# A change to a kernel

A Trainium2 kernel in Tile for eight cores. Each change is traced through the code before it is run; then its result is given, and at the end why.

## The inputs

From the reference program:

~~~python
kernel_name = 'mk_cond_resid_d2_seqx_r8_b22b8f'
~~~

The reference program's inputs, by name, type and shape, before any split over the cores:

~~~text
x: bfloat16 [32, 128, 128]
fside_Bx1x1024x16_0: bfloat16 [32, 1, 128, 16]
cond_1024: bfloat16 [32, 128]
L0_cond_W: bfloat16 [128, 128]
L0_cond_fc_bias: bfloat16 [128]
L1_cond_gate_w: bfloat16 [384, 4]
L1_cond_gate_b: bfloat16 [4]
L1_cond_time_w: bfloat16 [128, 8]
L1_cond_time_b: bfloat16 [8]
L1_cond_ew1: bfloat16 [4, 128, 512]
L1_cond_eb1: bfloat16 [4, 512]
L1_cond_ew2: bfloat16 [4, 512, 128]
L1_cond_eb2: bfloat16 [4, 128]
L1_cond_sw1: bfloat16 [128, 512]
L1_cond_sb1: bfloat16 [512]
L1_cond_sw2: bfloat16 [512, 128]
L1_cond_sb2: bfloat16 [128]
~~~

## The kernel

This version passes the check below.

~~~python
import numpy as np
import ml_dtypes
import concourse.bass as bass
import concourse.tile as tile
from concourse import mybir
from concourse.libnrt import (
    PhysicalAddress,
    get_dma_mask_from_physical,
    logical_to_physical_core_id,
)
ACT = mybir.ActivationFunctionType
OP = mybir.AluOpType
AX = mybir.AxisListType
ENG = mybir.EngineType
BF = mybir.dt.bfloat16
F32 = mybir.dt.float32
U32 = mybir.dt.uint32
B = 4
L = 128
D = 128
E = 4
H = 512
NC = 4
R = 16
T = B * L
LH = 42
WB = H + NC
W2 = H + 128 + 2
ACT_BIAS = ((1, 1), (2, 1))
NFULL, NHP, NWP = 128.0, 86.0, 86.0
PAD = -1.0e38
WARM = 4
HF = L // 2
def input_shard_spec():
    core = ("core_a", "core_b", "hbm")
    return {
        "x": (core, None, None),
        "fside_Bx1x1024x16_0": (core, None, None, None),
        "cond_1024": (core, None),
    }
def _token_masks():
    c = np.ones((128, E), np.float32)
    c[LH : 2 * LH, 1] = 0.0
    c[0:LH, 2] = 0.0
    c = np.concatenate([c[0::2], c[1::2]])
    return c.astype(ml_dtypes.bfloat16)
def _batch_constants():
    c = np.zeros((5, B, L), np.float32)
    for b in range(B):
        c[b, b, :] = 1.0
    c[4] = 1.0
    return c.reshape(5, B * L).astype(ml_dtypes.bfloat16)
def kernel(tc: tile.TileContext, ins: dict, outs: list) -> None:
    nc = tc.nc
    out = outs[0]
    x, fs, cond = ins["x"], ins["fside_Bx1x1024x16_0"], ins["cond_1024"]
    g = lambda n: ins["L1_cond_" + n]
    cs_d = nc.inline_tensor(_token_masks(), name="token_masks")
    cr_d = nc.inline_tensor(_batch_constants(), name="consts_batch")
    with (
        tc.sbuf_pool(name="w", bufs=1) as wp,
        tc.psum_pool(name="ps", bufs=1) as pp,
    ):
        def S(shape, dt, name):
            return wp.tile(shape, dt, name=name)
        def P(shape, dt, name, tag="big"):
            return pp.tile(shape, dt, name=name, tag=tag, bufs={"big": 4, "a": 3, "small": 1}[tag])
        x_sb = S([128, 4, 128], BF, "x_sb")
        v_sb = S([128, 128], BF, "v_sb")
        v4 = S([128, B, 128], BF, "v4")
        w_sb = S([128, 128], BF, "w_sb")
        ident = S([128, 128], BF, "ident")
        warm = S([128, 512], BF, "warm")
        lh_aug = S([128, 128], BF, "lh_aug")
        rh_aug = S([128, B, L], BF, "rh_aug")
        cs = S([128, E], BF, "cs")
        sel0 = S([128, 128], BF, "sel0")
        sb1b = S([128, NC], BF, "sb1b")
        sb1 = S([128, NC], F32, "sb1")
        sw1 = S([128, H], BF, "sw1")
        sw2 = S([128, NC, D], BF, "sw2")
        ew1 = S([128, E, WB], BF, "ew1")
        ew2 = S([128, E, W2], BF, "ew2")
        misc = S([128, D], BF, "misc")
        gw = S([128, 3, E], BF, "gw")
        gb = S([128, E], BF, "gb")
        tw = S([128, 2 * E], BF, "tw")
        tb1 = S([128, 2 * E], F32, "tb1")
        one8 = S([128, 2 * E], F32, "one8")
        gn = S([128, 3, E], F32, "gn")
        tb = S([128, 2 * E], BF, "tb")
        ones = S([128, 128], F32, "ones")
        one0 = S([128, 128], F32, "one0")
        sft8 = S([128, B, 8], F32, "sft8")
        pgs = S([128, B, 8], F32, "pgs")
        rhf = rh_aug[:].rearrange("q b l -> q (b l)")
        with tc.manual_schedule(engines={ENG.PE, ENG.Activation, ENG.DVE, ENG.Pool, ENG.SP}):
            nc.vector.memset(v4[:], 0.0)
            nc.vector.memset(lh_aug[64:128, :], 0.0)
            nc.vector.memset(warm[:], 0.0)
            nc.vector.memset(v_sb[:, B * R:128], 0.0)
            nc.vector.memset(rhf[64:128, :], 0.0)
            nc.vector.memset(sel0[:], 0.0)
            nc.vector.memset(sel0[0:1, :], 1.0)
            nc.vector.memset(misc[:], 0.0)
            nc.vector.memset(ones[:], 1.0)
            nc.vector.memset(one0[:], 0.0)
            nc.vector.memset(one0[0:1, :], 1.0)
            nc.vector.memset(sft8[:], PAD)
            nc.vector.memset(pgs[:], 0.0)
            nc.vector.memset(ew2[:, :, H:W2], 0.0)
            nc.vector.memset(gn[:, 0, :], 1.0 / NFULL)
            nc.vector.memset(gn[:, 1, :], 1.0 / NHP)
            nc.vector.memset(gn[:, 2, :], 1.0 / NWP)
            nc.vector.memset(one8[:, 0:E], 1.0)
            nc.vector.memset(one8[:, E:2 * E], 0.0)
            nc.gpsimd.memset(ident[:], 1.0)
            nc.gpsimd.affine_select(out=ident[:], in_=ident[:], pattern=[[-1, 128]], compare_op=OP.is_equal,
                                    fill=0.0, base=0, channel_multiplier=1)
            dg = S([128, 2], F32, "dg")
            nc.scalar.activation(dg[:, 0:1], warm[:, 0:1], ACT.Gelu)
            v_diag = bass.AP(v4.tensor, v4[:].offset, [list(v4[:].ap[0]), [128 + R, B], [1, R]])
            nc.sync.dma_start(out=x_sb[:], in_=x[:, :, :].flatten().rearrange("(p j i) -> p j i", p=128, j=4))
            nc.scalar.dma_start(out=w_sb[:], in_=ins["L0_cond_W"][:, :])
            nc.scalar.dma_start(out=tb[:], in_=g("time_b")[:].unsqueeze(0).to_broadcast([128, 2 * E]))
            nc.sync.dma_start(out=v_diag, in_=fs[:, 0, :, :].rearrange("b i r -> i b r"))
            nc.sync.dma_start(out=lh_aug[68:69, :], in_=ins["L0_cond_fc_bias"][:].unsqueeze(0))
            nc.sync.dma_start(out=gw[:], in_=g("gate_w")[:, :].rearrange("(c p) e -> p c e", p=128))
            nc.sync.dma_start(out=sw1[:], in_=g("sw1")[:, :])
            nc.sync.dma_start(out=sb1b[:], in_=g("sb1")[:].rearrange("(p c) -> p c", c=NC))
            nc.sync.dma_start(out=sw2[:], in_=g("sw2")[:, :].rearrange("(p c) d -> p c d", c=NC))
            nc.sync.dma_start(out=ew1[:, :, H:WB], in_=g("eb1")[:, :].rearrange("e (p c) -> p e c", c=NC))
            nc.sync.dma_start(out=ew1[:, :, 0:H], in_=g("ew1")[:, :, :].rearrange("e d h -> d e h"))
            nc.sync.dma_start(out=ew2[:, :, 0:H], in_=g("ew2")[:, :, :].rearrange("e (p c) d -> p e (c d)", c=NC))
            nc.gpsimd.dma_start(out=lh_aug[64:68, :], in_=cond[:, :])
            nc.gpsimd.dma_start(out=rhf[64:69, :], in_=cr_d[:, :])
            nc.gpsimd.dma_start(out=tw[:], in_=g("time_w")[:, :])
            nc.gpsimd.dma_start(out=gb[:], in_=g("gate_b")[:].unsqueeze(0).to_broadcast([128, E]))
            nc.gpsimd.dma_start(out=misc[0:1, :], in_=g("sb2")[:].unsqueeze(0))
            wm_ps = P([128, 512], F32, "wm_ps", "a")
            def busy(n, wm_ps=wm_ps):
                nc.tensor.matmul(wm_ps[:, 0:n], warm[:, 0:128], warm[:, 0:n], start=True, stop=True)
            for _ in range(WARM):
                busy(512)
            xT = S([128, T], BF, "xT")
            xTv = xT[:].rearrange("i (b t p h) -> i h t b p", b=B, t=2, h=2)
            xp = [P([128, 2, 128], BF, f"xp{h}") for h in range(2)]
            for j in range(4):
                nc.tensor.transpose(xp[j // 2][:, j % 2, :], x_sb[:, j, :], ident[:])
            nc.vector.tensor_copy(v_sb[:, 0:B * R].rearrange("i (b r) -> i b r", b=B), v_diag)
            for h in range(2):
                bs = slice(2 * h, 2 * h + 2)
                ph = slice(64 * h, 64 * h + 64)
                nc.vector.tensor_copy(xTv[:, 0, :, bs, :], xp[0][:, :, ph].rearrange("i t (b p) -> i t b p", b=2))
                nc.scalar.copy(xTv[:, 1, :, bs, :], xp[1][:, :, ph].rearrange("i t (b p) -> i t b p", b=2))
            sm_ps = P([128, 256], BF, "sm_ps", "a")
            nc.tensor.transpose(sm_ps[:, 128:256], w_sb[:], ident[:])
            nc.tensor.transpose(sm_ps[:, 0:128], v_sb[:], ident[:])
            wT = S([128, 128], BF, "wT")
            busy(256)
            nc.scalar.copy(wT[:], sm_ps[:, 128:256])
            nc.scalar.copy(lh_aug[0:64, :], sm_ps[0:64, 0:128])
            x1T = S([128, T], BF, "x1T")
            sp = P([128, 128], F32, "sp", "small")
            condT = sp[:, 0:4]
            mod_ps = sp[:, 24:24 + 2 * E * B].rearrange("p (b e) -> p b e", b=B)
            lg_ps = sp[:, 56:56 + 8 * B]
            yps = []
            z_ps = [P([128, L], F32, f"z1_ps{b}") for b in range(B)]
            zv = lambda b: z_ps[b][:]
            for b in range(B):
                nc.tensor.matmul(zv(b), v4[:, b, :], xT[:, b * L:(b + 1) * L], start=True, stop=True, skip_group_check=True)
            for b in range(B):
                if b % 2 == 0:
                    nc.vector.tensor_scalar(rh_aug[0:64, b, :], z_ps[b][0:64, :], 1.0 / (L * R), None, OP.mult)
                else:
                    nc.scalar.mul(rh_aug[0:64, b, :], z_ps[b][0:64, :], 1.0 / (L * R))
            for h in range(2):
                y_ps = P([128, 256], F32, f"y_ps{h}", "a")
                nc.tensor.matmul(y_ps[:], wT[:], xT[:, h * 256:(h + 1) * 256], start=True, stop=False)
                yps.append(y_ps)
                if h == 0:
                    nc.tensor.matmul(condT, lh_aug[:], ident[:, 64:68], start=True, stop=True)
            sig = S([128, B], F32, "sig")
            nc.scalar.activation(sig[:], condT, ACT.Tanh, scale=0.5)
            for h in range(2):
                sl = slice(h * 256, (h + 1) * 256)
                nc.tensor.matmul(yps[h][:], lh_aug[:], rhf[:, sl], start=False, stop=True)
            gl = []
            for h in range(2):
                gl.append(S([128, 256], BF, f"gl{h}"))
                nc.scalar.activation(gl[h][:], yps[h][:], ACT.Gelu)
            nc.scalar.activation(dg[:, 1:2], warm[:, 0:1], ACT.Gelu_apprx_tanh)
            nc.scalar.dma_start(out=cs[:], in_=cs_d[:, :])
            nc.scalar.dma_start(out=ew2[0:1, :, H:H + D], in_=g("eb2")[:, :].unsqueeze(0))
            fill_ps = P([128, 512], F32, "fill_ps", "a")
            busy(256, fill_ps)
            G = S([128, E, 4], F32, "G")
            gs = S([128, 3, E], F32, "gs")
            nc.gpsimd.tensor_tensor(gs[:], gw[:], gn[:], OP.mult)
            nc.gpsimd.tensor_tensor(G[:, :, 0:2], gs[:, 1:3, :].rearrange("p c e -> p e c"),
                                    gs[:, 0, :].unsqueeze(2).to_broadcast([128, E, 2]), OP.add)
            nc.gpsimd.tensor_tensor(G[:, :, 2:4], G[:, :, 0:1].to_broadcast([128, E, 2]),
                                    gs[:, 2, :].unsqueeze(2).to_broadcast([128, E, 2]), OP.add)
            nc.gpsimd.tensor_tensor(tb1[:], tb[:], one8[:], OP.add)
            silu = S([128, B], F32, "silu")
            nc.vector.scalar_tensor_tensor(silu[:], sig[:], 1.0, condT, OP.add, OP.mult)
            pm = S([128, B, 2 * E], F32, "pm")
            nc.vector.scalar_tensor_tensor(pm[:], silu[:].unsqueeze(2).to_broadcast([128, B, 2 * E]), 0.5,
                                           tw[:].unsqueeze(1).to_broadcast([128, B, 2 * E]), OP.mult, OP.mult)
            nc.tensor.matmul(mod_ps.rearrange("p b e -> p (b e)"), ones[:], pm[:].rearrange("p b e -> p (b e)"), start=True, stop=True)
            busy(512, fill_ps)
            nc.gpsimd.tensor_copy(sb1[:], sb1b[:])
            m1 = S([128, B, 2 * E], F32, "m1")
            for h in range(2):
                sl = slice(h * 256, (h + 1) * 256)
                nc.vector.tensor_tensor(x1T[:, sl], gl[h][:], xT[:, sl], OP.add)
            nc.vector.tensor_tensor(m1[:], mod_ps, tb1[:].unsqueeze(1).to_broadcast([128, B, 2 * E]), OP.add)
            segs = S([128, 4, B], F32, "segs")
            gbs = S([128, B, E], F32, "gbs")
            Gs = S([128, B, E, 4], F32, "Gs")
            x1p = x1T[:].rearrange("d (b t q) -> d b t q", b=B, t=2)
            x1s = x1p[:, :, :, 0:HF - 1].rearrange("d b t (s q) -> d b s t q", s=3)
            def segments(h):
                bs = slice(2 * h, 2 * h + 2)
                nc.vector.tensor_reduce(segs[:, 0:3, bs].rearrange("d s b -> d b s"), x1s[:, bs, :, :, :], AX.XY, OP.add)
            segments(0)
            nc.gpsimd.tensor_tensor(Gs[:], G[:].unsqueeze(1).to_broadcast([128, B, E, 4]),
                                    m1[:, :, 0:E].unsqueeze(3).to_broadcast([128, B, E, 4]), OP.mult)
            segments(1)
            nc.gpsimd.tensor_tensor(segs[:, 3, :], x1p[:, :, 0, HF - 1], x1p[:, :, 1, HF - 1], OP.add)
            nc.gpsimd.tensor_tensor(gbs[:], m1[:, :, 0:E], gb[:].unsqueeze(1).to_broadcast([128, B, E]), OP.mult)
            nc.gpsimd.tensor_tensor(sft8[:, :, 0:4], gbs[:], m1[:, :, E:2 * E], OP.add)
            pg = S([128, B, E, 4], F32, "pg")
            nc.vector.tensor_tensor(pg[:], segs[:].rearrange("d s b -> d b s").unsqueeze(2).to_broadcast([128, B, E, 4]), Gs[:], OP.mult)
            nc.vector.tensor_reduce(pgs[:, :, 0:4], pg[:], AX.X, OP.add)
            s_ps = P([128, B, D], F32, "s_ps", "a")
            def residual():
                for b in range(B):
                    nc.tensor.matmul(s_ps[:, b, :], x1T[:, b * L:(b + 1) * L], ident[:], start=(b == 0), stop=False, skip_group_check=True)
            hs = S([128, NC, T], BF, "hs")
            sw1v = sw1[:].rearrange("d (p c) -> d c p", c=NC)
            def shared1(c):
                h_ps = P([128, T], F32, "h_ps")
                nc.tensor.matmul(h_ps[:], sw1v[:, c, :], x1T[:], start=True, stop=True)
                return h_ps
            def shared_act(c, h_ps):
                nc.scalar.activation(hs[:, c, :], h_ps[:], ACT.Gelu_apprx_tanh, bias=sb1[:, c:c + 1])
            hps = [shared1(c) for c in range(NC - 1)]
            nc.tensor.matmul(lg_ps, one0[:], sft8[:].rearrange("p b e -> p (b e)"), start=True, stop=False)
            nc.tensor.matmul(lg_ps, ones[:], pgs[:].rearrange("p b e -> p (b e)"), start=False, stop=True)
            hps.append(shared1(NC - 1))
            residual()
            for c in range(NC):
                shared_act(c, hps[c])
            z8 = lg_ps.rearrange("p (b e) -> p b e", b=B)
            vmax = S([128, B, 8], F32, "vmax")
            idx = S([128, B, 8], U32, "idx")
            def top(b):
                nc.vector.max(vmax[:, b, :], z8[:, b, :])
            def top_index(b):
                nc.vector.max_index(idx[:, b, :], vmax[:, b, :], z8[:, b, :])
            for b in range(B):
                top(b)
                if b == 2:
                    top_index(0)
            touch = S([128, 2], BF, "touch")
            nc.vector.tensor_copy(touch[:], ew1[:, 0, H - 1:H + 1])
            df = S([128, B, E], F32, "df")
            nc.gpsimd.tensor_tensor(df[:], vmax[:, :, 0:4], vmax[:, :, 0:1].to_broadcast([128, B, E]), OP.subtract)
            th = S([128, B, E], F32, "th")
            nc.scalar.activation(th[:], df[:], ACT.Tanh, scale=0.5)
            def shared2(c):
                for b in range(B):
                    nc.tensor.matmul(s_ps[:, b, :], hs[:, c, b * L:(b + 1) * L], sw2[:, c, :], start=False, stop=(c == NC - 1), skip_group_check=True)
            why = "max_index over four gate logits followed by -1e38 padding: the top two are below four"
            ew1f = ew1[:].rearrange("d e h -> d (e h)")
            ew2f = ew2[:].rearrange("p e c -> p (e c)")
            w1s, w2s, hp, bsel = {}, {}, {}, {}
            def load_index(eng, b0, b1):
                _, vals = nc.values_load_multi_w_load_instructions(
                    idx[0:1, b0:b1, 0:2], engines={eng}, min_val=0, max_val=3, skip_runtime_bounds_check_because=why)
                return {(b, k): vals[2 * (b - b0) + k] for b in range(b0, b1) for k in range(2)}
            def fetch1(b, k):
                if (b, k) in ACT_BIAS:
                    bsel[b, k] = S([128, NC], F32, f"bsel{b}{k}")
                    nc.vector.tensor_copy(bsel[b, k][:], ew1f[:, bass.ds(ev[b, k] * WB + H, NC)])
            def fetch2(b, k, eng, regs):
                w2s[b, k] = w2b[b][:, k, :]
                eng.tensor_copy(w2s[b, k], ew2f[:, bass.ds(regs[b, k] * W2, W2)])
            wk = S([128, B, 2], F32, "wk")
            wm = S([128, B, 2], F32, "wm")
            w2b = [S([128, 2, W2], BF, f"w2s{b}") for b in range(B)]
            def token_weight(b):
                nc.vector.tensor_tensor(wm[:, b, :], wk[:, b, :], w2b[b][:, :, H + D], OP.mult)
            def up(b, k):
                pe_bias = (b, k) not in ACT_BIAS
                p_ps = P([128, NC, L], F32, "p_ps")
                base = qv[b, k] * WB
                if pe_bias:
                    nc.tensor.matmul(p_ps[:], ident[:], ew1f[:, bass.ds(base + H, NC)].unsqueeze(2).to_broadcast([128, NC, L]), start=True, stop=False, skip_group_check=True)
                for c in range(NC):
                    nc.tensor.matmul(p_ps[:, c, :], ew1f[:, bass.ds(base + c, 128, step=NC)], x1T[:, b * L:(b + 1) * L],
                                     start=(c == 0 and not pe_bias), stop=(c == NC - 1), skip_group_check=True)
                hp[b, k] = S([128, NC, L], BF, f"hp{b}{k}")
                if pe_bias:
                    nc.scalar.activation(hp[b, k][:], p_ps[:], ACT.Gelu_apprx_tanh)
                else:
                    for c in range(NC):
                        nc.scalar.activation(hp[b, k][:, c, :], p_ps[:, c, :], ACT.Gelu_apprx_tanh, bias=bsel[b, k][:, c:c + 1])
            def yv(b, k):
                return y_ps[(2 * b + k) % 4][:, (2 * b + k) // 4, :]
            def down(b, k):
                nc.tensor.matmul(yv(b, k), sel0[:], w2s[b, k][:, H:H + D], start=True, stop=False, skip_group_check=True)
                for c in range(NC):
                    nc.tensor.matmul(yv(b, k), hp[b, k][:, c, :], w2s[b, k][:, c * D:(c + 1) * D], start=False,
                                     stop=(c == NC - 1), skip_group_check=True)
            ev = {}
            pv = load_index(ENG.Pool, 0, 1)
            s_sb = S([128, B, D], F32, "s_sb")
            def s_copy(b0, b1):
                nc.scalar.copy(s_sb[:, b0:b1, :], s_ps[:, b0:b1, :])
            shared2(0)
            shared2(1)
            qv = load_index(ENG.PE, 0, 1)
            for b in range(B):
                nc.tensor.matmul(s_ps[:, b, :], sel0[:], misc[:], start=False, stop=False, skip_group_check=True)
            for c in range(2, NC - 1):
                shared2(c)
            fetch1(0, 0)
            fetch1(0, 1)
            den = S([128, B, E], F32, "den")
            for b in range(1, B):
                top_index(b)
            nc.vector.tensor_scalar(den[:], th[:], -1.0, 1.0, OP.mult, OP.add)
            ev.update(load_index(ENG.DVE, 0, B))
            up(0, 0)
            shared2(NC - 1)
            s_copy(0, 4)
            up(0, 1)
            qv.update(load_index(ENG.PE, 1, B))
            y_tags = ("a", "a", "small", "a")
            y_ps = [P([128, 2, D], F32, f"yy_ps{i}", t) for i, t in enumerate(y_tags)]
            nc.gpsimd.tensor_copy(ew2[:, :, H + D], cs[:])
            fetch2(0, 0, nc.gpsimd, pv)
            fetch2(0, 1, nc.gpsimd, pv)
            pv.update(load_index(ENG.Pool, 1, B))
            fetch2(1, 0, nc.gpsimd, pv)
            fetch2(1, 1, nc.gpsimd, pv)
            fetch2(2, 0, nc.gpsimd, pv)
            fetch2(2, 1, nc.gpsimd, pv)
            fetch2(3, 0, nc.gpsimd, pv)
            nc.vector.reciprocal(den[:], den[:])
            fetch1(1, 0)
            ex = S([128, B, E], F32, "ex")
            nc.vector.scalar_tensor_tensor(ex[:], th[:], 1.0, den[:], OP.add, OP.mult)
            fetch1(1, 1)
            zs = S([128, B], F32, "zs")
            nc.vector.tensor_reduce(zs[:], ex[:], AX.X, OP.add)
            e12 = S([128, B], F32, "e12")
            nc.vector.tensor_tensor(e12[:], ex[:, :, 0], ex[:, :, 1], OP.add)
            fetch1(2, 0)
            nc.vector.scalar_tensor_tensor(zs[:], zs[:], 1e-8, e12[:], OP.mult, OP.add)
            fetch1(2, 1)
            nc.vector.reciprocal(zs[:], zs[:])
            nc.vector.tensor_tensor(wk[:], ex[:, :, 0:2], zs[:].unsqueeze(2).to_broadcast([128, B, 2]), OP.mult)
            gat = [S([HF, 8, 2 * D], BF, f"gather{b}") for b in range(B)]
            o_sb = [S([HF, 2 * D], BF, f"o_sb{b}") for b in range(B)]
            t_sb = [S([128, D], F32, f"t_sb{b}") for b in range(B)]
            def finish(b, k, halves=(0, 1)):
                if k == 0:
                    nc.vector.scalar_tensor_tensor(t_sb[b][:], yv(b, 0), wm[:, b, 0:1], s_sb[:, b, :], OP.mult, OP.add)
                else:
                    for t in halves:
                        ps = slice(t * HF, (t + 1) * HF)
                        nc.vector.scalar_tensor_tensor(o_sb[b][:, t * D:(t + 1) * D], yv(b, 1)[ps, :], wm[ps, b, 1:2],
                                                       t_sb[b][ps, :], OP.mult, OP.add)
            def tail(b, k):
                down(b, k)
                finish(b, k)
            up(1, 0)
            fetch1(3, 0)
            token_weight(0)
            fetch1(3, 1)
            tail(0, 0)
            up(1, 1)
            tail(0, 1)
            up(2, 0)
            token_weight(1)
            tail(1, 0)
            up(2, 1)
            tail(1, 1)
            up(3, 0)
            fetch2(3, 1, nc.vector, ev)
            token_weight(2)
            tail(2, 0)
            up(3, 1)
            token_weight(3)
            down(2, 1)
            finish(2, 1, (0,))
            tail(3, 0)
            down(3, 1)
            finish(2, 1, (1,))
            finish(3, 1)
        phys_of = {n4: [logical_to_physical_core_id(lg, n4, trn_type="TRN2") for lg in range(128)] for n4 in (0, 1)}
        outw = out[:, :, :].rearrange("(r b) (q t) d -> b q r (t d)", b=B, t=2)
        gats = [gat[b][:] for b in range(B)]
        with tc.collective(replica_groups=[list(range(8))], shared_outs=gats, sems=B) as cc:
            for arm in tc.SwitchCoreId([ENG.Pool, ENG.SP]):
                ph = phys_of[arm.node_id_4 & 1]
                rank = arm.logical % 8
                lg0 = arm.logical % 128
                root = ph[lg0 - rank]
                mask = lambda r: get_dma_mask_from_physical(ph[lg0 - rank + r], root)
                if rank == 0:
                    total = sum(mask(r).bit_count() for r in range(1, 8))
                    cc.wait_entry_barrier(synchronizes=gats)
                    for b in range(B):
                        nc.gpsimd.dma_start(out=outw[b, :, 0, :], in_=o_sb[b][:])
                    for b in range(B):
                        cc.wait_inc(cc.sems[b], total, acquire=[gats[b]])
                        nc.sync.dma_start(out=outw[b, :, 1:8, :], in_=gat[b][:, 1:8, :])
                else:
                    pa = PhysicalAddress.from_phys(root)
                    for b in range(B):
                        cc.remote_dma(gat[b][:, rank, :], o_sb[b][:], remote_sem=cc.sems[b],
                                      pid=pa.pnc, routing_id=pa.rid, dma_engine_mask=mask(rank))
~~~

## The check

Each version is built for the chip and then run in the instruction-level simulator with its race detector on. The run must end, and the outputs must be finite and agree with the reference within bounds. A version can fail by a data race, a semaphore race, a deadlock, NaN or inf, wrong values, a read of memory that it has not written, or a refusal by the build. The simulator fills memory that was never written with NaN and refuses most reads of bytes that still belong to an earlier tile. Tile gives a tile its slot at its first write; tiles of one tag take their slots in the order in which the code first writes them, while other ready work may be reordered; a deadlock over slots is found when the kernel is built.

## Change 1, to the kernel above

~~~diff
--- before.py
+++ after.py
@@ -26,7 +26,8 @@
 LH = 42
 WB = H + NC
 W2 = H + 128 + 2
-ACT_BIAS = ((1, 1), (2, 1))
+ACT_BIAS = ((1, 0), (2, 1))
+DVE_BIAS = ((0, 1), (1, 1), (2, 0))
 NFULL, NHP, NWP = 128.0, 86.0, 86.0
 PAD = -1.0e38
 WARM = 4
@@ -251,7 +252,7 @@
             nc.tensor.matmul(lg_ps, ones[:], pgs[:].rearrange("p b e -> p (b e)"), start=False, stop=True)
             hps.append(shared1(NC - 1))
             residual()
-            for c in range(NC):
+            for c in range(NC - 1):
                 shared_act(c, hps[c])
             z8 = lg_ps.rearrange("p (b e) -> p b e", b=B)
             vmax = S([128, B, 8], F32, "vmax")
@@ -270,6 +271,7 @@
             nc.gpsimd.tensor_tensor(df[:], vmax[:, :, 0:4], vmax[:, :, 0:1].to_broadcast([128, B, E]), OP.subtract)
             th = S([128, B, E], F32, "th")
             nc.scalar.activation(th[:], df[:], ACT.Tanh, scale=0.5)
+            shared_act(NC - 1, hps[NC - 1])
             def shared2(c):
                 for b in range(B):
                     nc.tensor.matmul(s_ps[:, b, :], hs[:, c, b * L:(b + 1) * L], sw2[:, c, :], start=False, stop=(c == NC - 1), skip_group_check=True)
@@ -281,10 +283,9 @@
                 _, vals = nc.values_load_multi_w_load_instructions(
                     idx[0:1, b0:b1, 0:2], engines={eng}, min_val=0, max_val=3, skip_runtime_bounds_check_because=why)
                 return {(b, k): vals[2 * (b - b0) + k] for b in range(b0, b1) for k in range(2)}
-            def fetch1(b, k):
-                if (b, k) in ACT_BIAS:
-                    bsel[b, k] = S([128, NC], F32, f"bsel{b}{k}")
-                    nc.vector.tensor_copy(bsel[b, k][:], ew1f[:, bass.ds(ev[b, k] * WB + H, NC)])
+            def fetch_bias(b, k):
+                bsel[b, k] = S([128, NC], F32, f"bsel{b}{k}")
+                nc.vector.tensor_copy(bsel[b, k][:], ew1f[:, bass.ds(ev[b, k] * WB + H, NC)])
             def fetch2(b, k, eng, regs):
                 w2s[b, k] = w2b[b][:, k, :]
                 eng.tensor_copy(w2s[b, k], ew2f[:, bass.ds(regs[b, k] * W2, W2)])
@@ -293,17 +294,24 @@
             w2b = [S([128, 2, W2], BF, f"w2s{b}") for b in range(B)]
             def token_weight(b):
                 nc.vector.tensor_tensor(wm[:, b, :], wk[:, b, :], w2b[b][:, :, H + D], OP.mult)
+            p_of = {}
             def up(b, k):
-                pe_bias = (b, k) not in ACT_BIAS
-                p_ps = P([128, NC, L], F32, "p_ps")
+                pe_bias = (b, k) not in ACT_BIAS + DVE_BIAS
+                p_ps = p_of[b, k] = P([128, NC, L], F32, "p_ps")
                 base = qv[b, k] * WB
                 if pe_bias:
                     nc.tensor.matmul(p_ps[:], ident[:], ew1f[:, bass.ds(base + H, NC)].unsqueeze(2).to_broadcast([128, NC, L]), start=True, stop=False, skip_group_check=True)
                 for c in range(NC):
                     nc.tensor.matmul(p_ps[:, c, :], ew1f[:, bass.ds(base + c, 128, step=NC)], x1T[:, b * L:(b + 1) * L],
                                      start=(c == 0 and not pe_bias), stop=(c == NC - 1), skip_group_check=True)
+            def bias_sum(b, k):
+                p_ps = p_of[b, k]
+                p_of[b, k] = S([128, NC, L], F32, f"pb{b}{k}")
+                nc.vector.tensor_tensor(p_of[b, k][:], p_ps[:], ew1f[:, bass.ds(ev[b, k] * WB + H, NC)].unsqueeze(2).to_broadcast([128, NC, L]), OP.add)
+            def up_act(b, k):
+                p_ps = p_of[b, k]
                 hp[b, k] = S([128, NC, L], BF, f"hp{b}{k}")
-                if pe_bias:
+                if (b, k) not in ACT_BIAS:
                     nc.scalar.activation(hp[b, k][:], p_ps[:], ACT.Gelu_apprx_tanh)
                 else:
                     for c in range(NC):
@@ -315,57 +323,11 @@
                 for c in range(NC):
                     nc.tensor.matmul(yv(b, k), hp[b, k][:, c, :], w2s[b, k][:, c * D:(c + 1) * D], start=False,
                                      stop=(c == NC - 1), skip_group_check=True)
-            ev = {}
-            pv = load_index(ENG.Pool, 0, 1)
             s_sb = S([128, B, D], F32, "s_sb")
             def s_copy(b0, b1):
                 nc.scalar.copy(s_sb[:, b0:b1, :], s_ps[:, b0:b1, :])
-            shared2(0)
-            shared2(1)
-            qv = load_index(ENG.PE, 0, 1)
-            for b in range(B):
-                nc.tensor.matmul(s_ps[:, b, :], sel0[:], misc[:], start=False, stop=False, skip_group_check=True)
-            for c in range(2, NC - 1):
-                shared2(c)
-            fetch1(0, 0)
-            fetch1(0, 1)
-            den = S([128, B, E], F32, "den")
-            for b in range(1, B):
-                top_index(b)
-            nc.vector.tensor_scalar(den[:], th[:], -1.0, 1.0, OP.mult, OP.add)
-            ev.update(load_index(ENG.DVE, 0, B))
-            up(0, 0)
-            shared2(NC - 1)
-            s_copy(0, 4)
-            up(0, 1)
-            qv.update(load_index(ENG.PE, 1, B))
-            y_tags = ("a", "a", "small", "a")
-            y_ps = [P([128, 2, D], F32, f"yy_ps{i}", t) for i, t in enumerate(y_tags)]
-            nc.gpsimd.tensor_copy(ew2[:, :, H + D], cs[:])
-            fetch2(0, 0, nc.gpsimd, pv)
-            fetch2(0, 1, nc.gpsimd, pv)
-            pv.update(load_index(ENG.Pool, 1, B))
-            fetch2(1, 0, nc.gpsimd, pv)
-            fetch2(1, 1, nc.gpsimd, pv)
-            fetch2(2, 0, nc.gpsimd, pv)
-            fetch2(2, 1, nc.gpsimd, pv)
-            fetch2(3, 0, nc.gpsimd, pv)
-            nc.vector.reciprocal(den[:], den[:])
-            fetch1(1, 0)
-            ex = S([128, B, E], F32, "ex")
-            nc.vector.scalar_tensor_tensor(ex[:], th[:], 1.0, den[:], OP.add, OP.mult)
-            fetch1(1, 1)
-            zs = S([128, B], F32, "zs")
-            nc.vector.tensor_reduce(zs[:], ex[:], AX.X, OP.add)
-            e12 = S([128, B], F32, "e12")
-            nc.vector.tensor_tensor(e12[:], ex[:, :, 0], ex[:, :, 1], OP.add)
-            fetch1(2, 0)
-            nc.vector.scalar_tensor_tensor(zs[:], zs[:], 1e-8, e12[:], OP.mult, OP.add)
-            fetch1(2, 1)
-            nc.vector.reciprocal(zs[:], zs[:])
-            nc.vector.tensor_tensor(wk[:], ex[:, :, 0:2], zs[:].unsqueeze(2).to_broadcast([128, B, 2]), OP.mult)
+            o_sb = [S([HF, 2 * D], BF, f"o_sb{b}") for b in range(B)]
             gat = [S([HF, 8, 2 * D], BF, f"gather{b}") for b in range(B)]
-            o_sb = [S([HF, 2 * D], BF, f"o_sb{b}") for b in range(B)]
             t_sb = [S([128, D], F32, f"t_sb{b}") for b in range(B)]
             def finish(b, k, halves=(0, 1)):
                 if k == 0:
@@ -375,32 +337,84 @@
                         ps = slice(t * HF, (t + 1) * HF)
                         nc.vector.scalar_tensor_tensor(o_sb[b][:, t * D:(t + 1) * D], yv(b, 1)[ps, :], wm[ps, b, 1:2],
                                                        t_sb[b][ps, :], OP.mult, OP.add)
-            def tail(b, k):
-                down(b, k)
-                finish(b, k)
+            pv = load_index(ENG.Pool, 0, 1)
+            shared2(0)
+            nc.tensor.matmul(fill_ps[:, 0:2], ident[:], ew1[:, 0, H - 1:H + 1], start=True, stop=True)
+            shared2(1)
+            qv = load_index(ENG.PE, 0, 1)
+            up(0, 0)
+            shared2(2)
+            up(0, 1)
+            for b in range(B):
+                nc.tensor.matmul(s_ps[:, b, :], sel0[:], misc[:], start=False, stop=False, skip_group_check=True)
+            shared2(3)
+            qv.update(load_index(ENG.PE, 1, B))
+            y_tags = ("a", "a", "small", "a")
+            y_ps = [P([128, 2, D], F32, f"yy_ps{i}", t) for i, t in enumerate(y_tags)]
+            nc.gpsimd.tensor_copy(ew2[:, :, H + D], cs[:])
+            den = S([128, B, E], F32, "den")
+            ex = S([128, B, E], F32, "ex")
+            zs = S([128, B], F32, "zs")
+            e12 = S([128, B], F32, "e12")
+            for b in range(1, B):
+                top_index(b)
+            nc.vector.tensor_scalar(den[:], th[:], -1.0, 1.0, OP.mult, OP.add)
+            ev = load_index(ENG.DVE, 0, B)
+            fetch2(0, 0, nc.gpsimd, pv)
+            fetch2(0, 1, nc.gpsimd, pv)
+            pv.update(load_index(ENG.Pool, 1, B))
+            fetch2(1, 0, nc.gpsimd, pv)
+            fetch2(1, 1, nc.gpsimd, pv)
+            fetch2(2, 0, nc.gpsimd, pv)
+            fetch2(2, 1, nc.gpsimd, pv)
+            nc.vector.reciprocal(den[:], den[:])
+            fetch_bias(1, 0)
+            fetch_bias(2, 1)
+            nc.vector.scalar_tensor_tensor(ex[:], th[:], 1.0, den[:], OP.add, OP.mult)
+            up_act(0, 0)
+            bias_sum(0, 1)
+            s_copy(0, 4)
+            up_act(0, 1)
             up(1, 0)
-            fetch1(3, 0)
+            up_act(1, 0)
+            nc.vector.tensor_reduce(zs[:], ex[:], AX.X, OP.add)
+            nc.vector.tensor_tensor(e12[:], ex[:, :, 0], ex[:, :, 1], OP.add)
+            up(1, 1)
+            bias_sum(1, 1)
+            up_act(1, 1)
+            nc.vector.scalar_tensor_tensor(zs[:], zs[:], 1e-8, e12[:], OP.mult, OP.add)
+            down(0, 0)
+            fetch2(3, 0, nc.vector, ev)
+            nc.vector.reciprocal(zs[:], zs[:])
+            up(2, 0)
+            bias_sum(2, 0)
+            up_act(2, 0)
+            nc.vector.tensor_tensor(wk[:], ex[:, :, 0:2], zs[:].unsqueeze(2).to_broadcast([128, B, 2]), OP.mult)
+            down(0, 1)
+            fetch2(3, 1, nc.vector, ev)
             token_weight(0)
-            fetch1(3, 1)
-            tail(0, 0)
-            up(1, 1)
-            tail(0, 1)
-            up(2, 0)
+            up(2, 1)
+            up_act(2, 1)
+            finish(0, 0)
+            finish(0, 1)
             token_weight(1)
-            tail(1, 0)
-            up(2, 1)
-            tail(1, 1)
+            down(1, 0)
+            finish(1, 0)
             up(3, 0)
-            fetch2(3, 1, nc.vector, ev)
+            up_act(3, 0)
+            down(1, 1)
+            finish(1, 1)
             token_weight(2)
-            tail(2, 0)
+            token_weight(3)
             up(3, 1)
-            token_weight(3)
+            up_act(3, 1)
+            down(2, 0)
+            finish(2, 0)
             down(2, 1)
-            finish(2, 1, (0,))
-            tail(3, 0)
+            finish(2, 1)
+            down(3, 0)
+            finish(3, 0)
             down(3, 1)
-            finish(2, 1, (1,))
             finish(3, 1)
         phys_of = {n4: [logical_to_physical_core_id(lg, n4, trn_type="TRN2") for lg in range(128)] for n4 in (0, 1)}
         outw = out[:, :, :].rearrange("(r b) (q t) d -> b q r (t d)", b=B, t=2)
~~~

### Trace

1. The diff, hunk by hunk.
- Constants: `ACT_BIAS` becomes `((1, 0), (2, 1))`, and `DVE_BIAS` is new.
- Shared experts: `shared_act` now runs for c = 0..2 first, and `shared_act(NC - 1, ...)` follows the `th` activation (ACT queue, `hs`, fourth `h_ps`).
- `fetch1` becomes `fetch_bias`, without the membership test.
- `up` splits into `up` (PE), `bias_sum` (DVE, new SBUF tiles `pb..`) and `up_act` (ACT). `p_of` is a Python dict.
- The old sequence of index loads, fetches, bias fetches and softmax steps is removed. `o_sb` moves above `gat`.
- A new sequence takes its place. It holds a matmul into `fill_ps`, the index loads `pv`, `qv`, `ev` in new places, the `top_index` loop for b = 1..3 in a new place, `fetch2(3, 0, ...)` on DVE, and `down`/`finish` in a new order.

2. The delayed `shared_act(3)`. The tanh into `th` waits on Pool's `df`, which waits on DVE's `vmax`. Those come from `lg_ps`, whose matmuls PE issues before `shared1(3)`. None of them needs `hs[:, 3]`. `shared2(3)` is written after `shared_act(3)`, so its data is there. No cycle.

3. Tag "big", four slots. After `h_ps` 0..3 come p(0,0), p(0,1), p(1,0), p(1,1), p(2,0), p(2,1), p(3,0), p(3,1). Which release does each need?
- p(0,0), p(0,1), p(1,0) and p(1,1) need `shared_act` 0..3, all earlier in the code.
- p(2,0) needs `up_act(0, 0)`, and p(2,1) needs `bias_sum(0, 1)`, the only reader of that PSUM tile since `p_of` is rebound to `pb01`. Both are written before.
- p(3,0) needs `up_act(1, 0)` and p(3,1) needs `bias_sum(1, 1)`, both earlier.
Each awaited release precedes its first write, so this tag gives no deadlock.

4. Tag "a", three slots: wm, sm, y_ps0, y_ps1, fill, s_ps, yy0, yy1, yy3. The new `nc.tensor.matmul(fill_ps[:, 0:2], ident[:], ew1[:, 0, H - 1:H + 1], ...)` lengthens the life of `fill_ps`. Does anything need that slot sooner? `s_ps` takes the slot of `y_ps0`, and yy0 takes that of `y_ps1`. yy1 is first written in `down(0, 1)`, after the fill matmul. yy3 in `down(1, 1)` can have the bank of `s_ps` after `s_copy(0, 4)`, also earlier. yy2 takes the "small" slot once the `z8` readers are done, and they are written before `down(1, 0)`. Operands are bf16 from SBUF, and the output is two fp32 columns in a bank of its own, so the matmul is legal.

5. Accumulation in `s_ps`. The `residual` group opens with one `start=True` at b = 0, which clears the bits of the bank; the rest add or overwrite. The Trainium skill's PSUM page says `first_mm` clears bits over the whole bank and quadrants written. `up(0, 0)` and `up(0, 1)` now run between `shared2` calls, but into other banks. `misc` is added before `shared2(3)`. Sums unchanged.

6. `up` without the PE bias: `start=(c == 0 and not pe_bias)` clears the bank once, and c = 1..3 overwrite their own columns. For (0,1), (1,1) and (2,0), `bias_sum` adds `ew1f[ev * WB + H ...]`, broadcast to [128, 4, 128]. One operand is in PSUM and one in SBUF, with an SBUF fp32 output; shapes agree. For (1,0) and (2,1), `bsel` is fetched by `fetch_bias(1, 0)` and `fetch_bias(2, 1)` before `up_act`. The other three, (0,0), (3,0) and (3,1), keep the PE bias. Every pair gets its bias exactly once.

7. Now the index registers. Who writes `idx`? The only writers are the calls of `top_index(b)`, `nc.vector.max_index(idx[:, b, :], ...)`. In the kept part, `if b == 2: top_index(0)` writes only row b = 0. Rows 1..3 are written by `for b in range(1, B): top_index(b)`.

8. First trips: `pv = load_index(ENG.Pool, 0, 1)` and `qv = load_index(ENG.PE, 0, 1)` read `idx[0:1, 0:1, 0:2]`, row 0, already written. `up(0, 0)` and `up(0, 1)` use only `qv[0, k]`. These close.

9. The next load: `qv.update(load_index(ENG.PE, 1, B))` reads `idx[0:1, 1:4, 0:2]`. In the new text it stands right after `shared2(3)`. Then come `y_ps`, the Pool copy of `cs`, and the tiles `den`, `ex`, `zs`, `e12`; only after those comes the loop `top_index(1)`, `(2)`, `(3)`. Is there any earlier write of rows 1..3? There is no memset of `idx` in the list at the top, and the tile is made by `idx = S([128, B, 8], U32, "idx")` with no DMA. In the old text the loop stood before `up(0, 0)` and the load after `up(0, 1)`, so the order was write, then read. The change has inverted it.

10. Could a dependency still put the write first? Tile derives its order from the accesses as they are traced. At the PE load no writer of rows 1..3 has been traced, so it gets no wait on them; the later `max_index` is a write after a read and must wait for the load. Program order on PE and DVE cannot repair this, since the edge itself points the wrong way. On every schedule the load reads six words that nothing wrote. It is ordered against the later write, so it is no data race.

11. The consequence, if the read were let through: the words hold the NaN fill, far outside `max_val=3`, and the runtime check is skipped. `base = qv[1, 0] * WB` would then address `ew1f` out of bounds in `up(1, 0)`. That is the same kind of fault, met later.

12. Other loads: `ev = load_index(ENG.DVE, 0, B)` and `pv.update(load_index(ENG.Pool, 1, B))` both follow the `top_index` loop, so they read written rows. `ev` is bound before its first use by `fetch_bias(1, 0)`.

13. Remaining places. `wk` is written before `token_weight(0)`. `fetch2(3, 0, nc.vector, ev)` and `fetch2(3, 1, ...)` write `w2b[3]` before `token_weight(3)`. `finish(b, 0)` always precedes `finish(b, 1)`, and `s_copy` precedes both. `down(2, 0)` restarts the bank of yy0 after `finish(0, 0)` in the code, and the finished columns keep their data anyway. New SBUF is three tiles of 2 KiB per partition, which is small growth.

14. Weighing: slots, banks, biases and operands hold. The one certain fault is PE's load of `idx` rows 1..3 before any write. It should be met as a read of unwritten memory, before `up(1, 0)` and before any output. The less likely form is a refusal while building, or a NaN or an address fault further on.

Verdict before the run: it reads memory that it has not written, or goes out of bounds (chance of passing: 3 in 100).

### Result

The version read memory that it had not written, or went out of bounds.

~~~text
concourse.bass_interp.WorkerFailure: Worker process crashed during simulation: 1 (exit code 1), 2 (exit code 1), 3 (exit code 1), 4 (exit code 1), 5 (exit code 1), 6 (exit code 1), 7 (exit code 1), 8 (exit code 1)
Worker 1 raised RuntimeError: Attempt to read data for sbuf tensor idx_275 (id: 52) accessed memory that's uninitialized
(The other workers' errors are in this exception's `raised`, and on stderr.)
~~~

## Trying a fix

Step 9 found it: the uninitialized read of sbuf tensor idx_275 (id: 52) that worker 1 reports is the PE load `qv.update(load_index(ENG.PE, 1, B))`, traced before `top_index(1)` to `top_index(3)`. The repair writes rows 1 to 3 first by moving that loop above the load.

~~~diff
--- before.py
+++ after.py
@@ -349,4 +349,6 @@
                 nc.tensor.matmul(s_ps[:, b, :], sel0[:], misc[:], start=False, stop=False, skip_group_check=True)
             shared2(3)
+            for b in range(1, B):
+                top_index(b)
             qv.update(load_index(ENG.PE, 1, B))
             y_tags = ("a", "a", "small", "a")
@@ -357,6 +359,4 @@
             zs = S([128, B], F32, "zs")
             e12 = S([128, B], F32, "e12")
-            for b in range(1, B):
-                top_index(b)
             nc.vector.tensor_scalar(den[:], th[:], -1.0, 1.0, OP.mult, OP.add)
             ev = load_index(ENG.DVE, 0, B)
~~~

The three `max_index` writes are now traced before the PE load, so it waits for them. No DVE instruction stands between the two places, so the DVE order is unchanged, and those writes need only `vmax` and `z8`, so no cycle arises. No tile is added. The remaining risk is a fault that the early stop hid, such as an operand rule in `bias_sum`; that does not look likely. Chance of passing: 90 in 100.

The patched version passed the check.

The run confirms that writing rows 1 to 3 of `idx` before PE loads them is enough in the simulator; the patched version was not run on a chip. The patch cures the fault: the load now waits for writes that it needs. It gives up no part of the change and leaves the order of DVE's instructions as it was. The loads of rows 1 to 3 on Pool and DVE already followed the loop, so no other place needs mending.

## Why change 1 failed

This read of bytes that no write has filled is refused; the check lists a read of memory that the version has not written among the ways to fail. Tile derives dependencies from accesses in code order, so in straight code a load is never made to wait for a write that stands below it. Before the change, the loop over `top_index(b)` stood before `up(0, 0)` and PE's load of rows 1 to 3 after `up(0, 1)`, which gave the load its wait.

A chip would be harmed too: the code makes these words the base in `qv[b, k] * WB` with the bounds check skipped by `skip_runtime_bounds_check_because=why`, so leftover bytes would choose the weights. Not run on a chip.

The trace in hindsight. Steps 9 and 10 decided it, and they hold. The recount agrees: three rows of two words are six; two `ACT_BIAS` pairs, three `DVE_BIAS` pairs and three PE-biased ones make eight; each `pb` tile is 4 * 128 * 4 = 2048 bytes per partition.

Step 11 rested partly on a guess about what value the unread words would give; the run stopped at the read, so it stays not run. The patched version, which differs from the failing one only in the loop's place, settles the open doubts over bias and PSUM sums in steps 5 and 6, for the simulator only. It passed, so no second fault showed.

To carry over. When a change moves a register load or the loop that fills its index tile, list for each load the rows it reads and find, above it in the code, the write of each row; in straight code Tile cannot order a read behind a write that is issued later in the code.
